# A change to a kernel

A Trainium2 kernel in Tile for eight cores. Each change is traced through the code before it is run; then its result is given, and at the end why.

## The inputs

From the reference program:

~~~python
kernel_name = 'mk_prb_d1_jaxref_r8_12c2d6'
~~~

The reference program's inputs, by name, type and shape, before any split over the cores:

~~~text
L0_attn_hidden_states: bfloat16 [4, 512, 512]
L0_attn_Wq: bfloat16 [4096, 512]
L0_attn_Wk: bfloat16 [1024, 512]
L0_attn_Wv: bfloat16 [1024, 512]
L0_attn_Wo: bfloat16 [512, 4096]
L0_attn_Wg: bfloat16 [4096, 512]
L0_attn_Win: bfloat16 [32, 512]
L0_attn_dt_bias: bfloat16 [32]
L0_attn_A_log_bias: bfloat16 [32]
L0_attn_gnorm_w: bfloat16 [128]
L0_ffn_router_w: bfloat16 [512, 16]
L0_ffn_router_b: bfloat16 [16]
L0_ffn_router_bias: bfloat16 [16]
L0_ffn_ew1: bfloat16 [16, 512, 128]
L0_ffn_eb1: bfloat16 [16, 128]
L0_ffn_ew2: bfloat16 [16, 512, 128]
L0_ffn_eb2: bfloat16 [16, 128]
L0_ffn_ew3: bfloat16 [16, 128, 512]
L0_ffn_eb3: bfloat16 [16, 512]
L0_ffn_sw1: bfloat16 [512, 256]
L0_ffn_sb1: bfloat16 [256]
L0_ffn_sw2: bfloat16 [512, 256]
L0_ffn_sb2: bfloat16 [256]
L0_ffn_sw3: bfloat16 [256, 512]
L0_ffn_sb3: bfloat16 [512]
~~~

## The kernel

This version passes the check below.

~~~python
import ml_dtypes
import numpy as np
import concourse.bass as bass
from concourse import mybir
from concourse.libnrt import PhysicalAddress
from concourse.replica_groups import get_dma_mask_from_physical, logical_to_physical_core_id
BF = mybir.dt.bfloat16
F32 = mybir.dt.float32
I32 = mybir.dt.int32
ALU = mybir.AluOpType
ACT = mybir.ActivationFunctionType
AX = mybir.AxisListType
GROUP = [list(range(8))]
def input_shard_spec():
    seq = ("core_a", "core_b")
    a = "L0_attn_"
    f = "L0_ffn_"
    return {
        a + "hidden_states": (seq, None, None),
        a + "Wq": ("hbm", None),
        a + "Wk": ("hbm", None),
        a + "Wv": ("hbm", None),
        a + "Wg": ("hbm", None),
        a + "Win": ("hbm", None),
        a + "dt_bias": ("hbm",),
        a + "A_log_bias": ("hbm",),
        a + "Wo": (None, "hbm"),
        f + "ew1": ("hbm", None, None),
        f + "ew2": ("hbm", None, None),
        f + "ew3": ("hbm", None, None),
        f + "eb1": ("hbm", None),
        f + "eb2": ("hbm", None),
        f + "eb3": ("hbm", None),
        f + "sw1": (None, "hbm"),
        f + "sw2": (None, "hbm"),
        f + "sb1": ("hbm",),
        f + "sb2": ("hbm",),
        f + "sw3": ("hbm", None),
    }
def _tables():
    inv = 1.0 / 10000.0 ** (np.arange(0, 128, 2, dtype=np.float32) / 128)
    ang = np.arange(512, dtype=np.float32)[None, :] * inv[:, None]
    cos = np.concatenate([np.cos(ang), np.cos(ang)], 0)
    sin = np.concatenate([np.sin(ang), -np.sin(ang)], 0)
    ident = np.eye(128, dtype=np.float32)
    ones = np.ones((128, 128), np.float32)
    mask = np.where(np.arange(128)[None, :] >= np.arange(128)[:, None], 0.0, -1e30).astype(np.float32)
    hot = np.zeros((128, 16, 16), np.float32)
    for h in range(16):
        hot[:, h, h] = 1.0 / 128
    sel = np.zeros((128, 16, 128), np.float32)
    for h in range(16):
        for r in (0, 32, 64):
            sel[r + h, h, :] = 1.0
    idt = np.concatenate([ident, np.arange(128, dtype=np.float32)[:, None], np.tile(np.arange(8, 0, -1, dtype=np.float32), (128, 1))], 1)
    spread = np.zeros((128, 128), np.float32)
    for h in range(16):
        spread[h, h::16] = 1.0
    step = np.zeros((128, 4, 128), np.float32)
    spare = [r for r in range(128) if r >= 96 or r % 32 >= 16]
    for b, r in enumerate(spare):
        if b < 68:
            sel[r, :, b + 1:] = 1.0
            step[r, :, b] = -1e30
    for r in range(116, 128):
        step[r, (r - 116) % 4, :] = 1.0
    ca = np.concatenate([ident, ones, mask, hot.reshape(128, -1), spread], 1)
    cb = np.concatenate([cos, sin], 1)
    return [t.astype(ml_dtypes.bfloat16) for t in (ca, cb, np.concatenate([sel.reshape(128, -1), step.reshape(128, -1)], 1))] + [idt]
def kernel(tc, ins, outs):
    nc = tc.nc
    out = outs[0]
    I = {k.replace("L0_attn_", "").replace("L0_ffn_", ""): v for k, v in ins.items()}
    ca_np, cb_np, sel_np, id_np = _tables()
    ca_d = nc.inline_tensor(ca_np, name="ca_tab")
    cb_d = nc.inline_tensor(cb_np, name="cb_tab")
    sel_d = nc.inline_tensor(sel_np, name="sel_tab")
    id_d = nc.inline_tensor(id_np, name="id_tab")
    pid = nc.sync.partition_id()
    half = pid % 2
    NOSYNC = mybir.DependencyInfo(mybir.DependencyClass.NoSync, mybir.DependencyReason.DATA)
    sp_last = [None]
    def sp(ins_):
        if sp_last[0] is not None:
            tc.add_manual_dep(ins_.ins, sp_last[0].ins.name, NOSYNC, reason="sp order")
        sp_last[0] = ins_
        return ins_
    phase = {"ln": [], "silu": [], "ln2": []}
    def act(ph, *a, **k):
        ins_ = nc.scalar.activation(*a, **k)
        if ph == "silu":
            prev = phase["ln"] if not phase["silu"] else phase["silu"][:1]
        elif ph == "ln2":
            prev = phase["silu"] if not phase["ln2"] else phase["ln2"][:1]
        else:
            prev = phase["ln"][:1]
        for p in prev:
            tc.add_manual_dep(ins_.ins, p.ins.name, NOSYNC, reason="act table order")
        phase[ph].append(ins_)
        return ins_
    with (
        tc.tile_pool(name="const", bufs=1) as cp,
        tc.tile_pool(name="ov", bufs=1) as ov,
        tc.tile_pool(name="work", bufs=2) as wp,
        tc.tile_pool(name="psmm", bufs=3, space=bass.MemoryType.PSUM) as pmm,
        tc.tile_pool(name="pssc", bufs=2, space=bass.MemoryType.PSUM) as psc,
        tc.tile_pool(name="psy", bufs=2, space=bass.MemoryType.PSUM) as psy,
        tc.tile_pool(name="pso", bufs=1, space=bass.MemoryType.PSUM) as pso,
    ):
        def mm_tile(dt=F32, shape=(128, 512)):
            return pmm.tile(list(shape), dt, tag="mm", name="mm")
        x = cp.tile([128, 4, 512], BF, name="x")
        xv = I["hidden_states"][0].rearrange("(t p) d -> p t d", p=128)
        nc.scalar.dma_start(out=x[:, 1], in_=xv[:, 1])
        for t in (0, 2, 3):
            sp(nc.sync.dma_start(out=x[:, t], in_=xv[:, t]))
        identt = cp.tile([128, 128], BF, name="identt")
        nc.scalar.dma_start(out=identt[:], in_=ca_d[:, 0:128])
        ld0 = nc.scalar.preload_act_table_set("natural_log_exp_and_others")
        phase["ln"].append(ld0)
        ident = identt[:]
        onef = cp.tile([128, 1], F32, name="onef")
        nc.vector.memset(onef[:], 1.0)
        eps = cp.tile([128, 1], F32, name="eps")
        nc.vector.memset(eps[:], 1e-5)
        warm = cp.tile([128, 512], BF, name="warm")
        nc.vector.memset(warm[:], 0.0)
        wps = pso.tile([128, 512], F32, tag="o", name="wps")
        for i in range(9):
            nc.tensor.matmul(wps[:], warm[:, 0:128], warm[:], start=True, stop=True)
        ca = cp.tile([128, 640], BF, name="ca")
        ones, mask = (ca[:, 128 * i:128 * i + 128] for i in range(2))
        spread = ca[0:16, 512:640]
        hot = ca[:, 256:512].rearrange("p (h m) -> p h m", h=16)
        WinT = cp.tile([128, 4, 16], BF, name="WinT")
        WkT = ov.tile([128, 4, 512], BF, name="WkT", offset=40960)
        sp(nc.sync.dma_start_transpose(out=WkT[:], in_=I["Wk"][:, :]))
        sp(nc.sync.dma_start_transpose(out=WinT[:], in_=I["Win"][:, :]))
        dtb = cp.tile([16, 2], BF, name="dtb")
        nc.gpsimd.dma_start(out=dtb[:, 0:1], in_=I["dt_bias"][:].unsqueeze(1))
        nc.gpsimd.dma_start(out=dtb[:, 1:2], in_=I["A_log_bias"][:].unsqueeze(1))
        cb = cp.tile([128, 1024], BF, name="cb")
        cosT, sinS = cb[:, 0:512], cb[:, 512:1024]
        idf = cp.tile([128, 137], F32, name="idf")
        nc.gpsimd.dma_start(out=idf[:], in_=id_d[:, :])
        one8 = cp.tile([1, 8], F32, name="one8")
        nc.vector.memset(one8[:], 1.0)
        rw = cp.tile([128, 4, 16], BF, name="rw")
        nc.gpsimd.dma_start(out=rw[:], in_=I["router_w"][:, :].rearrange("(k p) e -> p k e", p=128))
        rb = cp.tile([128, 2, 16], BF, name="rb")
        nc.gpsimd.dma_start(out=rb[:, 0, :], in_=I["router_b"][:].partition_broadcast(128))
        nc.gpsimd.dma_start(out=rb[:, 1, :], in_=I["router_bias"][:].partition_broadcast(128))
        nc.gpsimd.dma_start(out=ca[:], in_=ca_d[:, 128:768])
        nc.gpsimd.dma_start(out=cb[:], in_=cb_d[:, :])
        xT = ov.tile([128, 4, 512], BF, name="xT", offset=36864)
        sp(nc.sync.dma_start_transpose(out=xT[:], in_=I["hidden_states"][0]))
        WvT = ov.tile([128, 4, 512], BF, name="WvT", offset=45056)
        sp(nc.sync.dma_start_transpose(out=WvT[:], in_=I["Wv"][:, :]))
        WqT = []
        WgT = []
        WoT = []
        def load_t(lst, name, g, pool, src, **k):
            t = pool.tile([128, 4, 512], BF, name=f"{name}{g}", **k)
            sp(nc.sync.dma_start_transpose(out=t[:], in_=src))
            lst.append(t)
        for g in range(2):
            load_t(WqT, "WqT", g, ov, I["Wq"][g * 512:(g + 1) * 512, :], offset=g * 4096)
        w1 = ov.tile([128, 9, 4, 128], BF, name="w1", offset=61440)
        w2 = ov.tile([128, 9, 4, 128], BF, name="w2", offset=70656)
        w3 = cp.tile([128, 8, 512], BF, name="w3")
        w3c = cp.tile([128, 512], BF, name="w3c")
        spl = []
        def late_loads(spl):
            spl[0]()
            load_t(WqT, "WqT", 2, ov, I["Wq"][1024:1536, :], offset=8192)
            spl[1]()
            load_t(WqT, "WqT", 3, ov, I["Wq"][1536:2048, :], offset=12288)
            for t, s in ((w1, "sw1"), (w2, "sw2")):
                sp(nc.sync.dma_start(out=t[:, 8], in_=I[s][:, :].rearrange("(k p) i -> p k i", p=128)))
            sp(nc.sync.dma_start(out=w3c[:], in_=I["sw3"][:, :]))
        G3 = cp.tile([128, 512], BF, name="G3")
        nc.gpsimd.dma_start(out=G3[:], in_=sel_d[:, 2048:2560])
        sel = cp.tile([128, 2048], BF, name="sel")
        nc.gpsimd.dma_start(out=sel[0:116, :], in_=sel_d[0:116, 0:2048])
        sel3 = sel[:].rearrange("p (h j) -> p h j", h=16)
        brow = cp.tile([3, 128], BF, name="brow")
        nc.gpsimd.dma_start(out=brow[0:1, :], in_=I["sb1"][:].unsqueeze(0))
        nc.gpsimd.dma_start(out=brow[1:2, :], in_=I["sb2"][:].unsqueeze(0))
        nc.gpsimd.dma_start(out=brow[2:3, :], in_=I["gnorm_w"][:].unsqueeze(0))
        eb1r = cp.tile([8, 128], BF, name="eb1r")
        nc.gpsimd.dma_start(out=eb1r[:], in_=I["eb1"][:, :])
        eb2r = cp.tile([8, 128], BF, name="eb2r")
        nc.gpsimd.dma_start(out=eb2r[:], in_=I["eb2"][:, :])
        eb3a = cp.tile([9, 512], BF, name="eb3a")
        nc.gpsimd.dma_start(out=eb3a[0:8, :], in_=I["eb3"][:, :])
        nc.gpsimd.dma_start(out=eb3a[8:9, :], in_=I["sb3"][:].unsqueeze(0))
        onerow = cp.tile([128, 128], F32, name="onerow")
        nc.vector.memset(onerow[:], 1.0)
        gl = cp.tile([9, 512], BF, name="gl")
        nc.vector.memset(gl[:], 0.5)
        st = cp.tile([128, 4, 6], F32, name="st")
        mv = cp.tile([128, 4, 2], F32, name="mv")
        rs = cp.tile([128, 4], F32, name="rs")
        nm = cp.tile([128, 4], F32, name="nm")
        xn = ov.tile([128, 4, 512], BF, name="xn", offset=32768)
        xnT = cp.tile([128, 4, 512], BF, name="xnT")
        tail = []
        def dummies(n):
            for _ in range(n):
                nc.tensor.matmul(wps[:], warm[:, 0:128], warm[:], start=True, stop=True)
        order = []
        pe = []
        tp = {}
        def chain(i, to=order):
            if to:
                tc.add_manual_dep(i.ins, to[-1].ins.name, NOSYNC, reason="start order")
            to.append(i)
            return i
        def stats(t):
            chain(nc.vector.bn_stats(out=st[:, t], in_=x[:, t]))
        def aggr(t):
            chain(nc.vector.bn_aggr(out=mv[:, t], in_=st[:, t]))
            chain(act("ln", rs[:, t:t + 1], mv[:, t, 1:2], ACT.Ln, bias=eps[:, 0:1]), tail)
            chain(act("ln", rs[:, t:t + 1], rs[:, t:t + 1], ACT.Exp, scale=-0.5), tail)
        def normed(t, n):
            last = chain(nc.vector.tensor_scalar(out=xn[:, t], in0=x[:, t], scalar1=mv[:, t, 0:1], scalar2=rs[:, t:t + 1], op0=ALU.subtract, op1=ALU.mult))
            tp[t] = mm_tile(BF, (128, 4, 128)) if t < 3 else psy.tile([128, 4, 128], BF, tag="y", name="tp3")
            for k in range(4):
                chain(nc.tensor.transpose(tp[t][:, k], xn[:, t, k * 128:(k + 1) * 128], ident), pe)
            for _ in range(n):
                chain(nc.tensor.matmul(wps[:], warm[:, 0:128], warm[:], start=True, stop=True), pe)
            return last
        def evac(t):
            if t == 2:
                chain(nc.vector.tensor_copy(out=xnT[:, :, t * 128:(t + 1) * 128], in_=tp[t][:]))
            else:
                chain(nc.scalar.activation(xnT[:, :, t * 128:(t + 1) * 128], tp[t][:], ACT.Copy), tail)
        stats(0)
        stats(1)
        aggr(0)
        aggr(1)
        stats(2)
        normed(0, 1)
        aggr(2)
        stats(3)
        normed(1, 2)
        aggr(3)
        evac(0)
        evac(1)
        normed(2, 2)
        lastcp = normed(3, 2)
        evac(2)
        evac(3)
        def proj(ps, lhs, rhs):
            for k in range(4):
                mm = nc.tensor.matmul(ps, lhs(k), rhs(k), start=(k == 0), stop=(k == 3))
            return mm
        def after(ins_, prev):
            tc.add_manual_dep(ins_.ins, prev.ins.name, NOSYNC, reason="start order")
            return ins_
        Win2 = cp.tile([128, 4, 2, 16], BF, name="Win2")
        after(nc.vector.tensor_copy(out=Win2[:], in_=WinT[:].unsqueeze(2).to_broadcast([128, 4, 2, 16])), lastcp)
        dbp = psy.tile([128, 2], F32, tag="y", name="dbp")
        nc.tensor.matmul(dbp[:], spread, dtb[:], start=True, stop=True)
        dtbf = cp.tile([128, 2], F32, name="dtbf")
        after(nc.vector.tensor_copy(out=dtbf[:], in_=dbp[:]), lastcp)
        zp = psy.tile([128, 128], F32, tag="y", name="zp")
        for c in range(4):
            proj(zp[32 * c:32 * c + 32, :], lambda k: Win2[:, k].rearrange("p a h -> p (a h)"), lambda k: xnT[:, k, c * 128:(c + 1) * 128])
        def dtile(name, i):
            return ov.tile([128, 128], F32, name=name, offset=49152 + 512 * i)
        nA = cp.tile([128, 1], F32, name="nA")
        after(act("ln", nA[:], dtbf[:, 1:2], ACT.Exp), tail[-1])
        z = dtile("z", 0)
        nc.vector.tensor_scalar(out=z[:], in0=zp[:], scalar1=dtbf[:, 0:1], scalar2=None, op0=ALU.add)
        za = dtile("za", 1)
        nc.vector.scalar_tensor_tensor(out=za[:], in0=z[:], scalar=-1.0, in1=z[:], op0=ALU.mult, op1=ALU.min)
        act("ln", za[:], za[:], ACT.Exp)
        act("ln", za[:], za[:], ACT.Ln, bias=1.0)
        dt = dtile("dt", 2)
        nc.vector.scalar_tensor_tensor(out=dt[:], in0=z[:], scalar=0.0, in1=za[:], op0=ALU.max, op1=ALU.add)
        gg = dtile("gg", 3)
        nc.vector.tensor_scalar(out=gg[:], in0=dt[:], scalar1=nA[:, 0:1], scalar2=-1.0, op0=ALU.mult, op1=ALU.mult)
        G = dtile("G", 4)
        nc.vector.tensor_tensor_scan(out=G[:], data0=onerow[:], data1=gg[:], initial=0.0, op0=ALU.mult, op1=ALU.add)
        ld = dtile("ld", 5)
        nc.vector.tensor_scalar(out=ld[:], in0=dt[:], scalar1=1e-30, scalar2=None, op0=ALU.max)
        act("ln", ld[:], ld[:], ACT.Ln)
        nc.vector.tensor_tensor(out=ld[:], in0=ld[:], in1=G[:], op=ALU.subtract)
        lp = ov.tile([128, 3, 128], BF, name="lp", offset=49152 + 512 * 10)
        lres = ld
        for part_ in range(3):
            nc.vector.tensor_copy(out=lp[:, part_], in_=lres[:])
            if part_ < 2:
                lr = dtile(f"lres{part_}", 12 + part_)
                nc.vector.tensor_tensor(out=lr[:], in0=lres[:], in1=lp[:, part_], op=ALU.subtract)
                lres = lr
        res = G
        for part_ in range(3):
            gh = ov.tile([128, 128], BF, name=f"gh{part_}", offset=49152 + 512 * 6 + 256 * part_)
            nc.vector.tensor_copy(out=gh[:], in_=res[:])
            for c in range(4):
                nc.vector.tensor_copy(out=G3[32 * part_:32 * part_ + 16, c * 128:(c + 1) * 128], in_=gh[32 * c:32 * c + 16, :])
            if part_ < 2:
                nres = dtile(f"res{part_}", 8 + part_)
                nc.vector.tensor_tensor(out=nres[:], in0=res[:], in1=gh[:], op=ALU.subtract)
                res = nres
        eg16 = cp.tile([128, 128], BF, name="eg16")
        act("ln", eg16[:], G[:], ACT.Exp)
        ldd = nc.dram_tensor("ld_dram", [3, 4, 32, 128], BF)
        spl.append(lambda: sp(nc.sync.dma_start(out=ldd[:, :, :, :].rearrange("l c h j -> (c h) l j"), in_=lp[:])))
        spl.append(lambda: sp(nc.sync.dma_start(out=sel3[116:128, :, :], in_=ldd[:, :, :, :].rearrange("l c h j -> (l c) h j")[:, 0:16, :])))
        late_loads(spl)
        egd = nc.dram_tensor("eg_dram", [4, 32, 128], BF)
        sp(nc.sync.dma_start(out=egd[:, :, :].rearrange("c h i -> (c h) i"), in_=eg16[:]))
        eG = ov.tile([128, 3, 16, 128], BF, name="eG", offset=32768)
        def tied(ins_, prev):
            return after(ins_, prev) if ins_.ins.engine == mybir.EngineType.DVE else ins_
        def rope(ps, dst, adder, mul=nc.vector):
            nc.scalar.activation(dst, ps[:], ACT.Copy)
            t1 = wp.tile([128, 512], BF, name="t1", tag="t1", bufs=3)
            tied(mul.tensor_tensor(out=t1[:], in0=dst, in1=cosT, op=ALU.mult), router_end)
            t2 = wp.tile([128, 512], BF, name="t2", tag="t2", bufs=3)
            tied(mul.tensor_tensor(out=t2[0:64], in0=dst[64:128], in1=sinS[64:128], op=ALU.mult), router_end)
            tied(mul.tensor_tensor(out=t2[64:128], in0=dst[0:64], in1=sinS[0:64], op=ALU.mult), router_end)
            adder.tensor_tensor(out=dst, in0=t1[:], in1=t2[:], op=ALU.add)
        kT = cp.tile([128, 4, 512], BF, name="kT")
        ktok = cp.tile([128, 4, 3, 128], BF, name="ktok")
        vt = cp.tile([128, 4, 512], BF, name="vt")
        kps = [mm_tile() for _ in range(3)] + [psc.tile([128, 512], F32, tag="sc", name="kp")]
        for hf in range(2):
            fs = slice(hf * 256, hf * 256 + 256)
            for g in range(4):
                proj(kps[g][:, fs], lambda k: WkT[:, k, g * 128:(g + 1) * 128], lambda k: xnT[:, k, fs])
        lg = psy.tile([128, 4, 16], F32, tag="y", name="lg")
        for t in range(4):
            proj(lg[:, t], lambda k: xT[:, k, t * 128:(t + 1) * 128], lambda k: rw[:, k, :])
        csp = psy.tile([128, 16], F32, tag="y", name="csp")
        proj(csp[:], lambda k: ones, lambda k: rw[:, k, :])
        cs = cp.tile([128, 16], F32, name="cs")
        nc.vector.tensor_copy(out=cs[:], in_=csp[:])
        L = cp.tile([128, 4, 16], F32, name="L")
        rbf = cp.tile([128, 2, 16], F32, name="rbf")
        nc.vector.tensor_scalar(out=nm[:], in0=mv[:, :, 0], scalar1=-1.0, scalar2=None, op0=ALU.mult)
        nc.vector.tensor_copy(out=rbf[:], in_=rb[:])
        for t in range(4):
            nc.vector.scalar_tensor_tensor(out=L[:, t], in0=cs[:], scalar=nm[:, t:t + 1], in1=lg[:, t], op0=ALU.mult, op1=ALU.add)
            nc.vector.scalar_tensor_tensor(out=L[:, t], in0=L[:, t], scalar=rs[:, t:t + 1], in1=rbf[:, 0], op0=ALU.mult, op1=ALU.add)
        r4 = cp.tile([128, 4], F32, name="r4")
        nc.vector.tensor_reduce(out=r4[:], in_=L[:], axis=AX.X, op=ALU.max)
        bc4 = lambda t: t.unsqueeze(2).to_broadcast([128, 4, 16])
        nc.vector.tensor_tensor(out=L[:], in0=L[:], in1=bc4(r4[:]), op=ALU.subtract)
        act("ln", L[:], L[:], ACT.Exp)
        nc.vector.tensor_reduce(out=r4[:], in_=L[:], axis=AX.X, op=ALU.add)
        nc.vector.reciprocal(out=r4[:], in_=r4[:])
        S = cp.tile([128, 4, 16], F32, name="S")
        nc.vector.tensor_tensor(out=S[:], in0=L[:], in1=bc4(r4[:]), op=ALU.mult)
        nc.vector.tensor_tensor(out=S[:], in0=S[:], in1=rbf[:, 1].unsqueeze(1).to_broadcast([128, 4, 16]), op=ALU.add)
        gm = cp.tile([128, 4, 4], F32, name="gm")
        nc.vector.tensor_reduce(out=gm[:], in_=S[:].rearrange("p t (g e) -> p (t g) e", g=4), axis=AX.X, op=ALU.max)
        mx = cp.tile([128, 4, 2], F32, name="mx")
        mn = cp.tile([128, 4, 2], F32, name="mn")
        nc.vector.tensor_tensor(out=mx[:], in0=gm[:, :, 0:2], in1=gm[:, :, 2:4], op=ALU.max)
        nc.vector.tensor_tensor(out=mn[:], in0=gm[:, :, 0:2], in1=gm[:, :, 2:4], op=ALU.min)
        th = cp.tile([128, 4, 2], F32, name="th")
        nc.vector.tensor_tensor(out=th[:, :, 0], in0=mx[:, :, 0], in1=mx[:, :, 1], op=ALU.min)
        nc.vector.tensor_tensor(out=th[:, :, 1], in0=mn[:, :, 0], in1=mn[:, :, 1], op=ALU.max)
        nc.vector.tensor_tensor(out=th[:, :, 0], in0=th[:, :, 0], in1=th[:, :, 1], op=ALU.max)
        kp = cp.tile([128, 4, 4], F32, name="kp")
        nc.vector.tensor_tensor(out=kp[:], in0=gm[:], in1=th[:, :, 0:1].to_broadcast([128, 4, 4]), op=ALU.is_lt)
        nc.vector.tensor_scalar(out=kp[:], in0=kp[:], scalar1=-1e30, scalar2=None, op0=ALU.mult)
        Sm = cp.tile([128, 4, 16], F32, name="Sm")
        nc.vector.tensor_tensor(out=Sm[:].rearrange("p t (g e) -> p (t g) e", g=4), in0=S[:].rearrange("p t (g e) -> p (t g) e", g=4),
                                in1=kp[:].rearrange("p t g -> p (t g)").unsqueeze(2).to_broadcast([128, 16, 4]), op=ALU.add)
        m8 = cp.tile([128, 4, 8], F32, name="m8")
        for t in range(4):
            nc.vector.max(out=m8[:, t], in_=Sm[:, t])
        nc.vector.tensor_tensor(out=Sm[:], in0=Sm[:], in1=m8[:, :, 1:2].to_broadcast([128, 4, 16]), op=ALU.is_ge)
        nc.vector.tensor_tensor(out=S[:], in0=S[:], in1=Sm[:], op=ALU.mult)
        gp = psy.tile([16, 512], F32, tag="y", name="gp")
        for t in range(4):
            nc.tensor.transpose(gp[:, t * 128:(t + 1) * 128], S[:, t], idf[:, 0:128])
        gT = cp.tile([16, 512], BF, name="gT")
        act("ln", gT[:], gp[:], ACT.Copy)
        cnp = psy.tile([1, 64], F32, tag="y", name="cnp")
        nc.tensor.matmul(cnp[:], onef[:], Sm[:].rearrange("p t e -> p (t e)"), start=True, stop=True)
        gd = nc.dram_tensor("gate_dram", [16, 512], BF)
        for g in range(2):
            load_t(WgT, "WgT", g, ov, I["Wg"][g * 512:(g + 1) * 512, :], offset=16384 + g * 4096)
        sp(nc.sync.dma_start(out=eG[:], in_=egd[1:4, 0:16, :].partition_broadcast(128)))
        sp(nc.sync.dma_start(out=gd[:, :], in_=gT[:]))
        key = cp.tile([1, 8], F32, name="key")
        kf = cp.tile([1, 8], F32, name="kf")
        ki = cp.tile([1, 16], I32, name="ki")
        idx = cp.tile([1, 8], F32, name="idx")
        dhalf = nc.vector.partition_id() % 2
        nc.vector.tensor_reduce(out=kf[:], in_=cnp[:].rearrange("p (t e) -> p e t", t=4)[:, bass.ds(dhalf * 8, 8), :], axis=AX.X, op=ALU.add)
        nc.vector.tensor_scalar(out=kf[:], in0=kf[:], scalar1=0.5, scalar2=8.0, op0=ALU.is_gt, op1=ALU.mult)
        nc.vector.tensor_tensor(out=kf[:], in0=kf[:], in1=idf[0:1, 129:137], op=ALU.add)
        nc.vector.max(out=key[:], in_=kf[:])
        nc.vector.tensor_scalar(out=kf[:], in0=key[:], scalar1=-1.0, scalar2=16.0, op0=ALU.mult, op1=ALU.add)
        nc.vector.tensor_scalar(out=idx[:], in0=kf[:], scalar1=7.5, scalar2=-8.0, op0=ALU.is_gt, op1=ALU.mult)
        nc.vector.tensor_tensor(out=idx[:], in0=idx[:], in1=kf[:], op=ALU.add)
        nc.vector.tensor_copy(out=ki[:, 8:16], in_=idx[:])
        router_end = nc.vector.tensor_copy(out=ki[:, 0:8], in_=key[:])
        _, which = nc.values_load_multi_w_load_instructions(
            ki[0:1, 8:16], engines=(mybir.EngineType.SP,), min_val=0, max_val=7,
            skip_runtime_bounds_check_because="a permutation of 0..7")
        gb = ov.tile([128, 8, 512], BF, name="gb", offset=45056)
        def load_slot(e):
            i = which[e]
            sp(nc.sync.dma_start(out=w1[:, e], in_=I["ew1"][bass.ds(i, 1), :, :].rearrange("e (k p) i -> p (e k) i", p=128)))
            sp(nc.sync.dma_start(out=w2[:, e], in_=I["ew2"][bass.ds(i, 1), :, :].rearrange("e (k p) i -> p (e k) i", p=128)))
            sp(nc.sync.dma_start(out=gb[:, e], in_=gd[bass.ds(half * 8 + i, 1), :].rearrange("e t -> (e t)").partition_broadcast(128)))
            sp(nc.sync.dma_start(out=w3[:, e], in_=I["ew3"][bass.ds(i, 1), :, :].rearrange("e i d -> i (e d)")))
        for e in range(4):
            load_slot(e)
            if e == 1:
                sp(nc.sync.dma_start(out=gl[0:8, :], in_=gd[bass.ds(half * 8, 8), :]))
        for g in range(2, 4):
            load_t(WgT, "WgT", g, ov, I["Wg"][g * 512:(g + 1) * 512, :], offset=16384 + g * 4096)
        for e in range(4, 8):
            load_slot(e)
        for g in range(4):
            load_t(WoT, "WoT", g, cp, I["Wo"][:, g * 512:(g + 1) * 512])
        for g in range(4):
            rope(kps[g], kT[:, g, :], nc.gpsimd, nc.gpsimd if g < 1 else nc.vector)
        for t in range(4):
            ps = mm_tile()
            proj(ps[:], lambda k: xnT[:, k, t * 128:(t + 1) * 128], lambda k: WvT[:, k, :])
            nc.scalar.activation(vt[:, t], ps[:], ACT.Copy)
        Pd = cp.tile([128, 4, 16, 128], BF, name="Pd")
        q = cp.tile([128, 16, 512], BF, name="q")
        def q_head(h):
            g = h // 4
            ps = mm_tile() if h < 14 else psy.tile([128, 512], F32, tag="y", name="ps")
            proj(ps[:], lambda k: WqT[g][:, k, (h % 4) * 128:(h % 4 + 1) * 128], lambda k: xnT[:, k, :])
            rope(ps, q[:, h, :], nc.vector if h % 4 == 3 else nc.gpsimd)
        def decay(h):
            gbp = psc.tile([128, 512], F32, tag="sc", name="gbp")
            nc.tensor.matmul(gbp[:], sel3[:, h, :], G3[:], start=True, stop=False)
            nc.tensor.matmul(gbp[:].rearrange("p (c i) -> p c i", c=4)[:, :, 68:128], ident, mask[:, 68:128].unsqueeze(1).to_broadcast([128, 4, 60]), start=False, stop=True)
            act("ln", Pd[:, :, h, :], gbp[:].rearrange("p (c i) -> p c i", c=4), ACT.Exp)
        bp = psy.tile([128, 3], BF, tag="y", name="bp")
        nc.tensor.transpose(bp[:], brow[:], ident[0:3, 0:3])
        bc = cp.tile([128, 18], F32, name="bc")
        gnw = cp.tile([128, 1], F32, name="gnw")
        nc.vector.tensor_copy(out=bc[:, 16:18], in_=bp[:, 0:2])
        nc.vector.tensor_copy(out=gnw[:], in_=bp[:, 2:3])
        gnc = gnw[:, 0:1]
        pick = cp.tile([8, 8], BF, name="pick")
        def pick_slots():
            ip = psy.tile([8, 8], F32, tag="y", name="ip")
            nc.tensor.matmul(ip[:], one8[:], idx[:], start=True, stop=True)
            nc.vector.tensor_scalar(out=pick[:], in0=ip[:], scalar1=idf[0:8, 128:129], scalar2=None, op0=ALU.is_equal)
        def bias_slots():
            bsp = psy.tile([128, 2, 8], F32, tag="y", name="bsp")
            for i, b in enumerate((eb1r, eb2r)):
                nc.tensor.matmul(bsp[:, i], b[:], pick[:], start=True, stop=True)
            nc.vector.tensor_copy(out=bc[:, 0:16], in_=bsp[:].rearrange("p a e -> p (a e)"))
        def hidden(e, act_, u, fill=lambda: None):
            b1c, b2c = (e, 8 + e) if e < 8 else (16, 17)
            p1 = mm_tile()
            proj(p1[:], lambda k: w1[:, e, k, :], lambda k: xnT[:, k, :])
            fill()
            s1 = wp.tile([128, 512], BF, name="s1", tag="s1")
            for hf in range(2):
                fs = slice(hf * 256, hf * 256 + 256)
                act_(s1[:, fs], p1[:, fs], ACT.Silu, bias=bc[:, b1c:b1c + 1])
                if e < 8:
                    nc.vector.tensor_tensor(out=s1[:, fs], in0=s1[:, fs], in1=gb[:, e, fs], op=ALU.mult)
                p2 = mm_tile(F32, (128, 256))
                proj(p2[:], lambda k: w2[:, e, k, :], lambda k: xnT[:, k, fs])
                nc.vector.scalar_tensor_tensor(out=u[:, fs], in0=p2[:], scalar=bc[:, b2c:b2c + 1], in1=s1[:, fs], op0=ALU.add, op1=ALU.mult)
        def down():
            for c in range(4):
                nc.tensor.matmul(acc[c][:], u8[:, c * 128:(c + 1) * 128], w3c[:], start=False, stop=False)
        def shared_hidden():
            ld1 = nc.scalar.preload_act_table_set("silu_and_others")
            for p in phase["ln"]:
                tc.add_manual_dep(ld1.ins, p.ins.name, NOSYNC, reason="act table order")
            phase["silu"].append(ld1)
            hidden(8, lambda *a, **k: act("silu", *a, **k), u8)
        u8 = cp.tile([128, 512], BF, name="u8")
        dnext = 0
        for h in range(16):
            want = min(16, max(0, ((h - 2) * 4) // 3 + 1))
            while dnext < want:
                decay(dnext)
                dnext += 1
            q_head(h)
            if h == 5:
                pick_slots()
            if h == 13:
                bias_slots()
                shared_hidden()
                ET = mybir.EngineType
                _, used = nc.values_load_multi_w_load_instructions(
                    ki[0:1, 0:8], engines=(ET.PE, ET.Activation, ET.DVE), min_val=1, max_val=16,
                    skip_runtime_bounds_check_because="a key of 1..16")
            if h >= 8 and h % 2 == 0:
                g = h // 2 - 4
                tp = mm_tile(BF, (128, 3, 128))
                for c in range(3):
                    nc.tensor.transpose(tp[:, c], kT[:, g, c * 128:(c + 1) * 128], ident)
                nc.scalar.activation(ktok[:, g], tp[:], ACT.Copy)
        sg = ov.tile([128, 16, 512], BF, name="sg", offset=0)
        yg = sg
        def gate(h):
            ps = mm_tile()
            mm = proj(ps[:], lambda k: WgT[h // 4][:, k, (h % 4) * 128:(h % 4 + 1) * 128], lambda k: xnT[:, k, :])
            act("silu", sg[:, h, :], ps[:], ACT.Silu)
            return mm
        acc = [psc.tile([128, 512], F32, tag="sc", name="acc"), psc.tile([128, 512], F32, tag="sc", name="acc"),
               psy.tile([128, 512], F32, tag="y", name="acc"), psy.tile([128, 512], F32, tag="y", name="acc")]
        for c in range(4):
            nc.tensor.matmul(acc[c][:], gl[:, c * 128:(c + 1) * 128], eb3a[:], start=True, stop=False)
        def slots(e):
            with tc.If(used[e] > 8):
                hidden(e, nc.scalar.activation, u8, down)
                nc.vector.tensor_copy(out=w3c[:], in_=w3[:, e, :])
                if e < 7:
                    slots(e + 1)
        slots(0)
        gate(0)
        gend = gate(1)
        for c in range(4):
            fin = nc.tensor.matmul(acc[c][:], u8[:, c * 128:(c + 1) * 128], w3c[:], start=False, stop=True)
            after(fin, gend)
        base = [ov.tile([128, 512], F32, name=f"base{c}", offset=45056 + 2048 * c) for c in range(4)]
        for c in range(4):
            nc.vector.scalar_tensor_tensor(out=base[c][:], in0=x[:, c], scalar=0.5, in1=acc[c][:], op0=ALU.mult, op1=ALU.add)
        St = ov.tile([128, 4, 2, 512], BF, name="St", offset=53248)
        def attn(g, c, late=False):
            cl = slice(c * 128, (c + 1) * 128)
            hs = slice(4 * g, 4 * g + 4)
            sc = psc.tile([128, 4, 128], F32, tag="sc", name="sc")
            nc.tensor.matmul(sc[:], kT[:, g, cl], q[:, hs, cl], start=True, stop=True)
            Pm = wp.tile([128, 4, 128], BF, name="Pm", tag="Pm")
            nc.vector.tensor_tensor(out=Pm[:], in0=sc[:], in1=Pd[:, c, hs, :], op=ALU.mult)
            if c < 3:
                xw = wp.tile([128, 4, 128], BF, name="xw", tag="xw")
                nc.gpsimd.tensor_tensor(out=xw[:], in0=vt[:, c, g * 128:(g + 1) * 128].unsqueeze(1).to_broadcast([128, 4, 128]),
                                        in1=Pd[:, c, hs, 127:128].to_broadcast([128, 4, 128]), op=ALU.mult)
                cps = mm_tile()
                nc.tensor.matmul(cps[:], ktok[:, g, c, :], xw[:].rearrange("p h e -> p (h e)"), start=True, stop=True)
                new, old = St[:, g, c % 2], St[:, g, (c + 1) % 2]
                if c == 0:
                    nc.scalar.activation(new, cps[:], ACT.Copy)
                else:
                    sd = wp.tile([128, 4, 128], BF, name="sd", tag="sd")
                    nc.gpsimd.tensor_tensor(out=sd[:], in0=old.rearrange("p (h e) -> p h e", h=4),
                                            in1=eG[:, c - 1, hs, 127:128].to_broadcast([128, 4, 128]), op=ALU.mult)
                    nc.vector.tensor_tensor(out=new, in0=cps[:], in1=sd[:].rearrange("p h e -> p (h e)"), op=ALU.add)
            yp = psy.tile([128, 4, 128], F32, tag="y", name="yp")
            nc.tensor.matmul(yp[:], vt[:, c, g * 128:(g + 1) * 128], Pm[:], start=True, stop=(c == 0))
            if c > 0:
                old = St[:, g, (c + 1) % 2]
                qd = wp.tile([128, 4, 128], BF, name="qd", tag="qd")
                nc.vector.tensor_tensor(out=qd[:], in0=q[:, hs, cl], in1=eG[:, c - 1, hs, :], op=ALU.mult)
                for j in range(4):
                    nc.tensor.matmul(yp[:, j], old[:, j * 128:(j + 1) * 128], qd[:, j, :], start=False, stop=(j == 3))
            nc.scalar.activation(q[:, hs, cl], yp[:], ACT.Square)
            if late:
                nc.vector.scalar_tensor_tensor(out=sg[:, hs, cl], in0=yp[:], scalar=gnc, in1=sg[:, hs, cl], op0=ALU.mult, op1=ALU.mult)
                return
            ysb = wp.tile([128, 4, 128], BF, name="ysb", tag="ysb")
            nc.scalar.activation(ysb[:], yp[:], ACT.Copy, scale=gnc)
            nc.vector.tensor_tensor(out=sg[:, hs, cl], in0=ysb[:], in1=sg[:, hs, cl], op=ALU.mult)
        every = [ov.tile([128, 8, 512], BF, name=f"every{c}", offset=(16384, 24576, 61440, 69632)[c]) for c in range(4)]
        part = [cp.tile([128, 512], BF, name=f"part{c}") for c in range(4)]
        def scale(c, g0=0, g1=4):
            cl = slice(c * 128, (c + 1) * 128)
            for g in range(g0, g1):
                hs = slice(4 * g, 4 * g + 4)
                if True:
                    ss = mm_tile(F32, (128, 4, 128))
                    nc.tensor.matmul(ss[:], ones, q[:, hs, cl], start=True, stop=True)
                    lnw = wp.tile([128, 4, 128], F32, name="lnw", tag="lnw")
                    act("ln2", lnw[:], ss[:], ACT.Ln, bias=eps[:, 0:1], scale=1.0 / 128)
                    rsw = wp.tile([128, 4, 128], BF, name="rsw", tag="rsw")
                    act("ln2", rsw[:], lnw[:], ACT.Exp, scale=-0.5)
                    nc.vector.tensor_tensor(out=yg[:, hs, cl], in0=rsw[:], in1=sg[:, hs, cl], op=ALU.mult)
        ops = {}
        def project(c, lo, hi, h0=0, h1=16):
            cl = slice(c * 128, (c + 1) * 128)
            if h0 == 0:
                ops[c, lo] = psc.tile([128, 512], F32, tag="sc", name="op") if c == 3 else pso.tile([128, 512], F32, tag="o", name="op")
            op = ops[c, lo]
            for h in range(h0, h1):
                nc.tensor.matmul(op[:, 0:hi - lo], yg[:, h, cl], WoT[h // 4][:, h % 4, lo:hi], start=(h == 0), stop=(h == 15))
            if h1 == 16:
                return nc.vector.tensor_tensor(out=part[c][:, lo:hi], in0=op[:, 0:hi - lo], in1=base[c][:, lo:hi], op=ALU.add)
        def exchange(c, lo, hi, sem):
            cl = slice(c * 128, (c + 1) * 128)
            ev = every[c][:].rearrange("p r f -> p (r f)")[:, 8 * lo:8 * hi].rearrange("p (r f) -> p r f", r=8)
            for arm in tc.SwitchCoreId([mybir.EngineType.Pool], n=128):
                me = arm.logical
                r = me % 8
                phys = [logical_to_physical_core_id(me - r + t) for t in (r, 0)]
                dst = PhysicalAddress.from_phys(phys[1])
                cc.remote_dma(ev[:, r, :], part[c][:, lo:hi], remote_sem=sem, pid=dst.pnc, routing_id=dst.rid,
                              dma_engine_mask=get_dma_mask_from_physical(*phys))
                if r == 0:
                    total = sum(
                        get_dma_mask_from_physical(logical_to_physical_core_id(me + t), phys[0]).bit_count() for t in range(8))
                    cc.wait_inc(sem, total, acquire=[ev])
        def recv(c, lo, hi, prev):
            cl = slice(c * 128, (c + 1) * 128)
            ev = every[c][:].rearrange("p r f -> p (r f)")[:, 8 * lo:8 * hi].rearrange("p (r f) -> p r f", r=8)
            e2 = ev.rearrange("p (s t) f -> p s t f", t=2)
            add = nc.vector.tensor_tensor(out=e2[:, :, 0], in0=e2[:, :, 0], in1=e2[:, :, 1], op=ALU.add)
            if prev is not None:
                after(add, prev)
            nc.sync.dma_start(out=out[:, cl, lo:hi].rearrange("s p d -> p s d"), in_=e2[:, :, 0])
        z_d = nc.inline_tensor(np.zeros((1, 4096), ml_dtypes.bfloat16), name="z_tab")
        def run(plan):
            for step in plan.split():
                if step[0] == "g":
                    gate(int(step[1:]))
                elif step[0] == "A":
                    attn(int(step[1]), int(step[2]), True)
                elif step[0] == "a":
                    attn(int(step[1]), int(step[2]))
                else:
                    scale(int(step[1]), int(step[2]), int(step[3]))
        run("g2 g3 a00 g4 a01 g5 g6 g7 a10 g8 a11 g9 a02 g10 g11 a20 g12 a12 g13 a21 a03 g14 a22 g15")
        for c in (2, 3, 0, 1):
            sp(nc.sync.dma_start(out=every[c][:].rearrange("p r f -> p (r f)"), in_=z_d[0, :].partition_broadcast(128)))
        ld2 = nc.scalar.preload_act_table_set("natural_log_exp_and_others")
        for p in phase["silu"]:
            tc.add_manual_dep(ld2.ins, p.ins.name, NOSYNC, reason="act table order")
        phase["ln2"].append(ld2)
        run("A30 s001 A31 s012 A13 s023 A32 s034")
        project(0, 0, 512, 0, 12)
        run("s101 A23 s112")
        project(0, 0, 512, 12, 16)
        with tc.collective(replica_groups=GROUP, shared_outs=[t[:] for t in every], sems=5) as cc:
            exchange(0, 0, 512, cc.sems[0])
            run("A33 s123 s134")
            p1 = project(1, 0, 512)
            run("s202 s224")
            exchange(1, 0, 512, cc.sems[1])
            recv(0, 0, 512, p1)
            run("s302")
            p2 = project(2, 0, 512)
            exchange(2, 0, 512, cc.sems[2])
            run("s324")
            recv(1, 0, 512, p2)
            p3 = project(3, 0, 256)
            exchange(3, 0, 256, cc.sems[3])
            p4 = project(3, 256, 512)
            exchange(3, 256, 512, cc.sems[4])
            recv(2, 0, 512, p3)
            recv(3, 0, 256, p4)
            recv(3, 256, 512, None)
~~~

## The check

Each version is built for the chip and then run in the instruction-level simulator with its race detector on. The run must end, and the outputs must be finite and agree with the reference within bounds. A version can fail by a data race, a semaphore race, a deadlock, NaN or inf, wrong values, a read of memory that it has not written, or a refusal by the build. The simulator fills memory that was never written with NaN and refuses most reads of bytes that still belong to an earlier tile. Tile gives a tile its slot at its first write; tiles of one tag take their slots in the order in which the code first writes them, while other ready work may be reordered; a deadlock over slots is found when the kernel is built. The race detector takes semaphore waits and drains, with what follows from them, as order. Queue order serves between TensorE's matmuls and transposes, except in the row-tile case below; on another engine it does not order a compute instruction's write after an earlier compute instruction's read, whatever the distance. It also counts as data races, when nothing orders them, two engines on one PSUM bank and 32-partition quadrant, reads included; two matmuls from different row tiles of one tiling mode into one bank and quadrant; and two Pool instructions in which different Q7 cores both read or both write the same 16 partitions, the cores being counted from each operand's start partition. A wait on an engine's compute instruction covers its earlier compute instructions. Most reads of SBUF or PSUM bytes last written under another tensor's name are refused, padding included.

## Change 1, to the kernel above

~~~diff
--- before.py
+++ after.py
@@ -624,16 +624,16 @@
                     attn(int(step[1]), int(step[2]))
                 else:
                     scale(int(step[1]), int(step[2]), int(step[3]))
-        run("g2 g3 a00 g4 a01 g5 g6 g7 a10 g8 a11 g9 a02 g10 g11 a20 g12 a12 g13 a21 a03 g14 a22 g15")
+        run("g2 g3 a00 g4 a01 g5 a02 g6 a03 g7 a10 g8 a11 g9 a12 g10 g11 a20 g12 a21 a13 g13 a22 g14 a23 g15")
         for c in (2, 3, 0, 1):
             sp(nc.sync.dma_start(out=every[c][:].rearrange("p r f -> p (r f)"), in_=z_d[0, :].partition_broadcast(128)))
         ld2 = nc.scalar.preload_act_table_set("natural_log_exp_and_others")
         for p in phase["silu"]:
             tc.add_manual_dep(ld2.ins, p.ins.name, NOSYNC, reason="act table order")
         phase["ln2"].append(ld2)
-        run("A30 s001 A31 s012 A13 s023 A32 s034")
+        run("A30 s001 A31 s012 s023 A32 s034")
         project(0, 0, 512, 0, 12)
-        run("s101 A23 s112")
+        run("s101 s112")
         project(0, 0, 512, 12, 16)
         with tc.collective(replica_groups=GROUP, shared_outs=[t[:] for t in every], sems=5) as cc:
             exchange(0, 0, 512, cc.sems[0])
~~~

### Trace

1. Hunk, first line: the `run` plan moves `a02` and `a03` forward, puts `a12` before `g10`, replaces the tail by `a21 a13 g13 a22 g14 a23 g15`, and adds `a13`, `a23`. It touches `q`, `sg`, `St`, `eG`, `Pd`, PSUM tags "sc", "y", "mm", work tags `Pm`, `xw`, `sd`, `qd`, `ysb`. Second: `A13` leaves the plan after `ld2`. Third: `A23` leaves the plan between the two parts of `project(0, ...)`. No tile, shape or semaphore is new.

2. Coverage. Is any (g, c) missing or done twice? Early now: 00 01 02 03, 10 11 12 13, 20 21 22 23. Late: 30 31 32, then 33 inside the collective. That is 16 distinct pairs. Gates: 0 and 1 before the plan, 2 to 15 once each. Complete.

3. Gates before use. `attn` multiplies `sg[:, hs, cl]`, heads 4g to 4g+3. First `a00` follows g0..g3. `a10` follows g4, g5, g6, g7, since the text reads `g6 a03 g7 a10`. `a20` follows g8..g11. `A30` follows g15. Had `a10` preceded `g7`, the gate write would have replaced the product; it does not.

4. State recurrence. `new, old = St[:, g, c % 2], St[:, g, (c + 1) % 2]`. For g=1: `a10` writes half 0; `a11` reads half 0 and writes half 1; `a12` reads half 1 and writes half 0; `a13` skips the write because `c < 3` fails and reads half (3+1)%2 = 0, as left by `a12`. The interposed `a20` and `a21` write `St[:, 2]`, other bytes. For g=2, the order is 20, 21, 22, 23 with only gates and `a13` between. g=0 runs consecutively. Could `a02` overwrite half 0 while the `a01` matmuls read it? These are tile accesses, so the write after read gets a semaphore; the order of code is what matters and it is right.

5. `q` is both operand and square buffer. In `attn(1,3)`, `sc` and `qd` read `q[:, 4:8, 384:512]`, then Square overwrites it. `scale` reads squares later. `scale(3,0,2)` needs 03 and 13; `scale(3,2,4)` needs 23 and 33; all come before. The column-1 scales `s101 s112 s123 s134` need 01, 11, 21, 31; also present. `s023` needs 20 and `s034` needs 30; present. No scale reads unsquared `q`.

6. Late against early form. Does dropping `True` for 13 and 23 alter the value? Late forms `(yp*gnc)*sg`. Early stores `yp*gnc` as bf16 in `ysb` and multiplies on VectorE. That costs one additional bf16 rounding, of the size already taken in columns 0 to 2. Both ysb operands are SBUF at partition 0. `Copy` with `scale=gnc` reads a written [128,1] fp32 tile.

7. Activation tables. `a13` and `a23` issue Square and Copy while the silu set is active or near the reload. The Trainium skill, "ScalarE: Activation LUTs", puts copy among the fillers in every set; Square already runs in early attention under silu. `ld2` waits for `phase["silu"]` only, and these calls need no particular set.

8. Slots. "sc" has two banks, initially `acc[0]`, `acc[1]`, released when `base` has read them; "y" likewise with `acc[2]`, `acc[3]`. Each attention takes one "sc", one "y", and one "mm" when c<3. Could reordered first writes form a cycle? Every manual edge points to code printed earlier, and for the slots that attention takes, the readers belong to earlier code than the next holder: `ysb` for `a13` waits on the product of `a21`. Over these slots, program order is a valid schedule. PSUM stays 3+2+2+1 = 8 banks; the "PSUM" page warns of two engines in one bank, and on `yp` the early form has only ScalarE reading after TensorE.

9. Overlays. `every0` at 16384 and `every1` at 24576 cover WgT bytes; the zero fill comes after g15, which makes the last read of `WgT[3]`. `St` spans 53248 to 61440 and `eG` 32768 to 45056; neither meets an `every` tile (61440 onward). `base` ends at 53248. So moved attention neither outlives nor predates its bytes. `eG` is loaded before `a01` as one transfer, so `a02`, `a03` find slices 1 and 2 written.

10. Collective. Removed `A13`, `A23` stood before the `tc.collective` block; `exchange`, `recv`, `p1` to `p4` and the five semaphores keep their order. `project(0,...,0,12)` reads heads 0 to 11 of column 0, scaled by `s001 s012 s023`. `project(0,...,12,16)` reads after `s034`.

11. Forecast: nothing found. The riskiest new access is `a13` reading `St[:, 1, 0]` after the interleaved `a20 a21`; it closes on `a12` writing that half with no later writer. A pass is expected.

Verdict before the run: it passes the check (chance of passing: 95 in 100).

### Result

The version passed the check.

## Why change 1 passed

A near version read memory that it had not written, or went out of bounds:

~~~text
concourse.bass_interp.WorkerFailure: Worker process crashed during simulation: 1 (exit code 1), 2 (exit code 1), 3 (exit code 1), 4 (exit code 1), 5 (exit code 1), 6 (exit code 1), 7 (exit code 1), 8 (exit code 1)
Worker 1 raised RuntimeError: Attempt to read data for sbuf tensor sg_917 (id: 139) accessed memory that's potentially conflicting with
- WqT2_323 (line 163, id: 60)
(The other workers' errors are in this exception's `raised`, and on stderr.)
~~~

From that version to this one:

~~~diff
--- before.py
+++ after.py
@@ -625,5 +625,5 @@
                 else:
                     scale(int(step[1]), int(step[2]), int(step[3]))
-        run("g2 g3 a00 g4 a01 g5 a02 g6 a03 g7 a10 g8 a11 g9 a12 g10 a20 g11 a21 g12 a13 g13 a22 g14 a23 g15")
+        run("g2 g3 a00 g4 a01 g5 a02 g6 a03 g7 a10 g8 a11 g9 a12 g10 g11 a20 g12 a21 a13 g13 a22 g14 a23 g15")
         for c in (2, 3, 0, 1):
             sp(nc.sync.dma_start(out=every[c][:].rearrange("p r f -> p (r f)"), in_=z_d[0, :].partition_broadcast(128)))
~~~

The plan string fixes which `sg` heads exist when `attn` multiplies into them. `attn(g, c)` reads `sg[:, hs, cl]` with `hs = slice(4 * g, 4 * g + 4)`, so `a20` needs heads 8 to 11. The passing text has `g8 a11 g9 a12 g10 g11 a20`, so all four gates are written first; `g4` to `g7` likewise precede `a10`.

The near version differs only in `g10 a20 g11 a21 g12 a13`, where the passing text has `g10 g11 a20 g12 a21 a13`. There `a20` reads head 11 before `gate(11)` writes it; the place of `g12` does not matter to `a21` or `a13`, which read heads 8 to 11 and 4 to 7. `sg` starts at offset 0 with 1024 bytes a head, so head 11 is bytes 11264 to 12287, inside `WqT2` at 8192 to 12287. The message names exactly that pair, `sg` reading over `WqT2`. The rule comes from the check and message: most reads of bytes last written under another tensor's name are refused, and this one was. Tile orders accesses from the order of the code, so it adds no dependency on a gate written later.

The moved `a13` is safe because `a12` has already written `St[:, 1, 0]`, and the squares for columns 1 and 3 still precede their `scale` calls.

On a chip. No chip run of this version is shown, and a pass in the simulator leaves that open.

The trace in hindsight. The forecast was right. Step 3 decided it by checking `g11` before `a20`. Its aside on `a10` before `g7` gave only the overwritten product; the near run shows that a refused read comes first for such an order.
Step 8 is false in "`ysb` for `a13` waits on the product of `a21`": the tag has two slots and the order is `a20 a21 a13`, so `a13` reuses the slot of `a20`.
Step 6 is incomplete in "already taken in columns 0 to 2": `a03` took that rounding in column 3 as well before the change.
The pass settles the doubts over slots and over the added rounding.

To carry over. When attention steps are moved among the gate steps that fill an overlaid tile, check for each moved step that every head in its slice was written under the new name earlier in the code.
